# Moving one of the eight rotated query-times-state products of the linear attention from GpSimd to VectorE, with its semaphore counts

A Trainium2 kernel in raw Bass, reviewed for correctness before it was run.

## The reference

~~~python
import numpy as np
import jax
import jax.numpy as jnp
def _softmax(x, axis=-1):
    return jax.nn.softmax(x, axis=axis)
def _gelu(x):
    return jax.nn.gelu(x, approximate=True)
def _silu(x):
    return jax.nn.silu(x)
def _sigmoid(x):
    return jax.nn.sigmoid(x)
def _layernorm(x, axis=-1, eps=1e-05):
    m = jnp.mean(x, axis=axis, keepdims=True)
    v = jnp.var(x, axis=axis, keepdims=True)
    return (x - m) / jnp.sqrt(v + eps)
def _scatter_add(tgt, idx, src, axis=0):
    return tgt.at[idx].add(src)
def _segment_sum(src, seg, n):
    return jax.ops.segment_sum(src, seg, n)
kernel_name = 'mk_sandwich_d1_jaxref_r8_e312d3'
def setup_inputs(seed: int=0):
    np.random.seed(seed)
    _w = jnp.asarray
    def _L0_attn_setup():
        import jax, jax.numpy as jnp
        import numpy as np
        EPS_FEAT = 1.0 + 0.0001
        EPS_DEN = 1e-06
        def _linear_attention(x, W_qkv, b_qkv, W_out, b_out, num_heads=16):
            B, L, D = x.shape
            H = num_heads
            E = D // H
            qkv = x @ W_qkv + b_qkv
            q, k, v = jnp.split(qkv, 3, axis=-1)
            q = q.reshape(B, L, H, E)
            k = k.reshape(B, L, H, E)
            v = v.reshape(B, L, H, E)
            q = jax.nn.elu(q * E ** (-0.5)) + EPS_FEAT
            k = jax.nn.elu(k) + EPS_FEAT
            qL = jnp.moveaxis(q, 1, 0)
            kL = jnp.moveaxis(k, 1, 0)
            vL = jnp.moveaxis(v, 1, 0)
            kv0 = jnp.zeros((B, H, E, E), dtype=x.dtype)
            ks0 = jnp.zeros((B, H, E), dtype=x.dtype)
            def step(carry, qkv_t):
                kv_s, k_s = carry
                q_t, k_t, v_t = qkv_t
                kv_s = kv_s + jnp.einsum('bhe,bhf->bhef', k_t, v_t)
                k_s = k_s + k_t
                num = jnp.einsum('bhe,bhef->bhf', q_t, kv_s)
                den = jnp.einsum('bhe,bhe->bh', q_t, k_s)[..., None] + EPS_DEN
                return ((kv_s, k_s), num / den)
            _, out = jax.lax.scan(step, (kv0, ks0), (qL, kL, vL))
            out = jnp.moveaxis(out, 0, 1).reshape(B, L, D)
            return out @ W_out + b_out
        key = jax.random.key(seed)
        k1, k2, k3 = jax.random.split(key, 3)
        B, L, D = (4, 512, 128)
        x = jax.random.normal(k1, (B, L, D), dtype=jnp.float32)
        W_qkv = jax.random.normal(k2, (D, 3 * D), dtype=jnp.float32) / np.sqrt(D)
        b_qkv = jnp.zeros((3 * D,), dtype=jnp.float32)
        W_out = jax.random.normal(k3, (D, D), dtype=jnp.float32) / np.sqrt(D)
        b_out = jnp.zeros((D,), dtype=jnp.float32)
        return {'x': x, 'W_qkv': W_qkv, 'b_qkv': b_qkv, 'W_out': W_out, 'b_out': b_out}
    _L0_attn_in = _L0_attn_setup()
    def _L0_ffn_setup():
        import jax, jax.numpy as jnp
        import numpy as np
        import math
        N_EMBD = 128
        HIDDEN = 4 * N_EMBD
        N_EXPERTS = 8
        TOP_K = 2
        B, T = (4, 256)
        def new_gelu(x):
            c = math.sqrt(2.0 / math.pi)
            return 0.5 * x * (1.0 + jnp.tanh(c * (x + 0.044715 * x * x * x)))
        def _moe_forward(x, Wfc_s, bfc_s, Wproj_s, bproj_s, Wr, Wfc, bfc, Wproj, bproj):
            Bb, Tt, C = x.shape
            xf = x.reshape(Bb * Tt, C)
            N = Bb * Tt
            shared = new_gelu(xf @ Wfc_s + bfc_s) @ Wproj_s + bproj_s
            logits = xf @ Wr
            probs = jax.nn.softmax(logits, axis=-1)
            topk_p, topk_i = jax.lax.top_k(probs, TOP_K)
            topk_p = topk_p / jnp.sum(topk_p, axis=-1, keepdims=True)
            gate = jnp.zeros((N, N_EXPERTS), dtype=xf.dtype)
            gate = gate.at[jnp.arange(N)[:, None], topk_i].add(topk_p)
            routed = jnp.zeros_like(xf)
            for e in range(N_EXPERTS):
                h = new_gelu(xf @ Wfc[e] + bfc[e]) @ Wproj[e] + bproj[e]
                routed = routed + h * gate[:, e:e + 1]
            return (shared + routed).reshape(Bb, Tt, C)
        key = jax.random.key(seed)
        ks = jax.random.split(key, 10)
        s = 0.02
        return {'x': jax.random.normal(ks[0], (B, T, N_EMBD), dtype=jnp.float32), 'Wfc_s': jax.random.normal(ks[1], (N_EMBD, HIDDEN), dtype=jnp.float32) * s, 'bfc_s': jnp.zeros((HIDDEN,), dtype=jnp.float32), 'Wproj_s': jax.random.normal(ks[2], (HIDDEN, N_EMBD), dtype=jnp.float32) * s, 'bproj_s': jnp.zeros((N_EMBD,), dtype=jnp.float32), 'Wr': jax.random.normal(ks[3], (N_EMBD, N_EXPERTS), dtype=jnp.float32) * s, 'Wfc': jax.random.normal(ks[4], (N_EXPERTS, N_EMBD, HIDDEN), dtype=jnp.float32) * s, 'bfc': jnp.zeros((N_EXPERTS, HIDDEN), dtype=jnp.float32), 'Wproj': jax.random.normal(ks[5], (N_EXPERTS, HIDDEN, N_EMBD), dtype=jnp.float32) * s, 'bproj': jnp.zeros((N_EXPERTS, N_EMBD), dtype=jnp.float32)}
    _L0_ffn_in = _L0_ffn_setup()
    _d = {'L0_attn_x': _L0_attn_in['x'], 'L0_attn_W_qkv': _L0_attn_in['W_qkv'], 'L0_attn_b_qkv': _L0_attn_in['b_qkv'], 'L0_attn_W_out': _L0_attn_in['W_out'], 'L0_attn_b_out': _L0_attn_in['b_out'], 'L0_ffn_Wfc_s': _L0_ffn_in['Wfc_s'], 'L0_ffn_bfc_s': _L0_ffn_in['bfc_s'], 'L0_ffn_Wproj_s': _L0_ffn_in['Wproj_s'], 'L0_ffn_bproj_s': _L0_ffn_in['bproj_s'], 'L0_ffn_Wr': _L0_ffn_in['Wr'], 'L0_ffn_Wfc': _L0_ffn_in['Wfc'], 'L0_ffn_bfc': _L0_ffn_in['bfc'], 'L0_ffn_Wproj': _L0_ffn_in['Wproj'], 'L0_ffn_bproj': _L0_ffn_in['bproj']}
    _x0 = _d['L0_attn_x']
    _d['L0_attn_x'] = jax.random.normal(jax.random.fold_in(jax.random.key(seed), 1), (16, 256, 128), dtype=_x0.dtype)
    del _x0
    return _d
def reference(L0_attn_x, L0_attn_W_qkv, L0_attn_b_qkv, L0_attn_W_out, L0_attn_b_out, L0_ffn_Wfc_s, L0_ffn_bfc_s, L0_ffn_Wproj_s, L0_ffn_bproj_s, L0_ffn_Wr, L0_ffn_Wfc, L0_ffn_bfc, L0_ffn_Wproj, L0_ffn_bproj):
    def _L0_attn_ref(x, W_qkv, b_qkv, W_out, b_out):
        import jax, jax.numpy as jnp
        import numpy as np
        EPS_FEAT = 1.0 + 0.0001
        EPS_DEN = 1e-06
        def _linear_attention(x, W_qkv, b_qkv, W_out, b_out, num_heads=16):
            B, L, D = x.shape
            H = num_heads
            E = D // H
            qkv = x @ W_qkv + b_qkv
            q, k, v = jnp.split(qkv, 3, axis=-1)
            q = q.reshape(B, L, H, E)
            k = k.reshape(B, L, H, E)
            v = v.reshape(B, L, H, E)
            q = jax.nn.elu(q * E ** (-0.5)) + EPS_FEAT
            k = jax.nn.elu(k) + EPS_FEAT
            qL = jnp.moveaxis(q, 1, 0)
            kL = jnp.moveaxis(k, 1, 0)
            vL = jnp.moveaxis(v, 1, 0)
            kv0 = jnp.zeros((B, H, E, E), dtype=x.dtype)
            ks0 = jnp.zeros((B, H, E), dtype=x.dtype)
            def step(carry, qkv_t):
                kv_s, k_s = carry
                q_t, k_t, v_t = qkv_t
                kv_s = kv_s + jnp.einsum('bhe,bhf->bhef', k_t, v_t)
                k_s = k_s + k_t
                num = jnp.einsum('bhe,bhef->bhf', q_t, kv_s)
                den = jnp.einsum('bhe,bhe->bh', q_t, k_s)[..., None] + EPS_DEN
                return ((kv_s, k_s), num / den)
            _, out = jax.lax.scan(step, (kv0, ks0), (qL, kL, vL))
            out = jnp.moveaxis(out, 0, 1).reshape(B, L, D)
            return out @ W_out + b_out
        return _linear_attention(x, W_qkv, b_qkv, W_out, b_out)
    def _L0_ffn_ref(x, Wfc_s, bfc_s, Wproj_s, bproj_s, Wr, Wfc, bfc, Wproj, bproj):
        import jax, jax.numpy as jnp
        import numpy as np
        import math
        N_EMBD = 128
        HIDDEN = 4 * N_EMBD
        N_EXPERTS = 8
        TOP_K = 2
        B, T = (4, 256)
        def new_gelu(x):
            c = math.sqrt(2.0 / math.pi)
            return 0.5 * x * (1.0 + jnp.tanh(c * (x + 0.044715 * x * x * x)))
        def _moe_forward(x, Wfc_s, bfc_s, Wproj_s, bproj_s, Wr, Wfc, bfc, Wproj, bproj):
            Bb, Tt, C = x.shape
            xf = x.reshape(Bb * Tt, C)
            N = Bb * Tt
            shared = new_gelu(xf @ Wfc_s + bfc_s) @ Wproj_s + bproj_s
            logits = xf @ Wr
            probs = jax.nn.softmax(logits, axis=-1)
            topk_p, topk_i = jax.lax.top_k(probs, TOP_K)
            topk_p = topk_p / jnp.sum(topk_p, axis=-1, keepdims=True)
            gate = jnp.zeros((N, N_EXPERTS), dtype=xf.dtype)
            gate = gate.at[jnp.arange(N)[:, None], topk_i].add(topk_p)
            routed = jnp.zeros_like(xf)
            for e in range(N_EXPERTS):
                h = new_gelu(xf @ Wfc[e] + bfc[e]) @ Wproj[e] + bproj[e]
                routed = routed + h * gate[:, e:e + 1]
            return (shared + routed).reshape(Bb, Tt, C)
        return _moe_forward(x, Wfc_s, bfc_s, Wproj_s, bproj_s, Wr, Wfc, bfc, Wproj, bproj)
    x = L0_attn_x
    x = x + _layernorm(_L0_attn_ref(_layernorm(x, axis=-1), L0_attn_W_qkv, L0_attn_b_qkv, L0_attn_W_out, L0_attn_b_out), axis=-1)
    x = x + _layernorm(_L0_ffn_ref(_layernorm(x, axis=-1), L0_ffn_Wfc_s, L0_ffn_bfc_s, L0_ffn_Wproj_s, L0_ffn_bproj_s, L0_ffn_Wr, L0_ffn_Wfc, L0_ffn_bfc, L0_ffn_Wproj, L0_ffn_bproj), axis=-1)
    return x
_drawn_inputs = setup_inputs
def setup_inputs(seed=0):
    import zlib
    import numpy as np
    out = dict(_drawn_inputs(seed))
    spreads = {'L0_attn_b_qkv': (0.0, 0.1),
     'L0_attn_b_out': (0.0, 0.1),
     'L0_ffn_bfc_s': (0.0, 0.1),
     'L0_ffn_bproj_s': (0.0, 0.1),
     'L0_ffn_bfc': (0.0, 0.1),
     'L0_ffn_bproj': (0.0, 0.1)}
    factors = {}
    for name, (base, spread) in spreads.items():
        noise = np.random.default_rng([zlib.crc32(name.encode()), seed]).standard_normal(out[name].shape)
        drawn = base * np.exp(spread * noise) if base else spread * noise
        out[name] = jnp.asarray(drawn.astype(out[name].dtype))
    for name, factor in factors.items():
        out[name] = (out[name] * factor).astype(out[name].dtype)
    return out
~~~

## The kernel before

This version passed the check below.

Parts that the change does not touch are left out, as marked.

~~~python
import struct
from contextlib import ExitStack
import concourse.bass as bass
from concourse import mybir
ALU = mybir.AluOpType
ACT = mybir.ActivationFunctionType
F32 = mybir.dt.float32
BF16 = mybir.dt.bfloat16
F32R = mybir.dt.float32r
I32 = mybir.dt.int32
U32 = mybir.dt.uint32
AX_X = mybir.AxisListType.X
P = 128
D = 128
H, E = 16, 8
L = 256
TILES = 4
STEP = TILES * P
HID = 512
CH = HID // P
NE = 8
BLK = 256
FEAT_EPS = 1e-4
DEN_EPS = 1e-6
LN_EPS = 1e-5
# ... lines 26 to 32 left out
def sandwich_kernel(nc, x, w_qkv, b_qkv, w_out, b_out, wfc_s, bfc_s, wproj_s, bproj_s, wr, wfc, bfc, wproj,
# ... lines 34 to 36 left out
    TOKENS = x_rows.shape[0]
    NS = TOKENS // STEP
    NT = TOKENS // P
    PAIRS = 2 * TOKENS
    NB = PAIRS // BLK + NE - 1
    SPARE = NB - PAIRS // BLK
    COUNTED = NS - 3
    EARLY = -(-(2 * STEP * COUNTED - NE * (BLK - 1)) // BLK)
    LIST = TOKENS + BLK
    ROW = D + 1
    WROW = HID + CH * D + CH + D
    B1_AT = HID + CH * D
    B2_AT = B1_AT + CH
    PADS = NE + SPARE
    NBUF = 6
    FREE = 2
    CLOSED = 2 * NBUF - 1
    CLOSES_AT = 2 * NBUF + 1
    assert NE // 2 <= CLOSED + 1 <= CLOSES_AT <= EARLY
    LATE_SEGS = NS * NE + 1
    READY = [max(EARLY + NE, 2 * STEP * (g + 1) // BLK + NE - 1) for g in range(NS)]
    assert READY[NS - 1] == NB
    Y_AFTER = {26: 0, 27: 1, 28: 2, 30: 3, 34: 4, 38: 5}
    SHARED_FROM = 24
    lists = nc.dram_tensor("expert_lists", [NE * LIST + SPARE * BLK, ROW], F32).ap()
    results = nc.dram_tensor("expert_results", [PAIRS + PADS * BLK, D], F32).ap()
    packed = nc.dram_tensor("packed_weights", [NE, P, WROW], F32).ap()
    with ExitStack() as ctx:
        def sb(name, shape, dt=F32):
            return ctx.enter_context(nc.sbuf_tensor(name, shape, dt))
        def bank(name, shape, dt=F32):
            return ctx.enter_context(nc.psum_tensor(name, shape, dt))
        def sem(name):
            return ctx.enter_context(nc.semaphore(name))
# ... lines 71 to 87 left out
        Y = shared[:].rearrange("p (n t k d) -> p n t k d", n=NS, t=TILES, k=2)
# ... lines 89 to 108 left out
        NBIAS = NE * CH + CH
# ... lines 110 to 121 left out
        X = sb("X", [P, NT, D])
        SH = sb("SH", [P, NT, D])
# ... lines 124 to 146 left out
        SUMS = sb("SUMS", [P, E, STEP // L, L + 1])
        KV = SUMS[:, :, :, 1:]
        own = sb("own", [P, STEP // L, L // 2])
        vr = sb("vr", [P, E, STEP])
        KC = early(STEP)
        pden = early(STEP)
        rden = sb("rden", [P, TILES, H])
        rden8 = early(TILES, E, H)
        qn = early(STEP)
        Z = sb("Z", [P, E, STEP])
        squares = early(TILES, D)
# ... lines 158 to 207 left out
        HALVED = 3
# ... lines 209 to 219 left out
        def ps_lg(i):
            return (bS if isinstance(i, int) and i >= NS else bB)[:, 64:64 + TILES * NE]
        ps_cnt = bB[:, 64 + TILES * NE:64 + TILES * NE + COUNTED * NE]
        ps_all = bS[:, 0:NS * NE]
        turned = [[bB[0:1, k * P:(k + 1) * P] for k in range(2)],
                  [bS[0:1, (2 + k) * P:(3 + k) * P] for k in range(2)]]
        def ps_rank(i):
            return (bS if isinstance(i, int) and i >= NS else bH)[:, 128:128 + TILES * NE]
        blk_t = [bT[:, 0:BLK], bH[:, 0:BLK]]
        blk_h = [[bV[0], bV[1]], [bA, bB]]
        blk_y = [bO, bS]
        half_bank = [blk_y[(NB - HALVED) % 2], blk_y[(NB - HALVED + 1) % 2]]
        def y_bank(b, m):
            return bO if isinstance(b, int) and b == 3 else blk_y[m % 2]
        late_h = [bH, bV[1], bV[0], bB]
        pair_h = [bH, bV[1], bH, bV[1]]
# ... lines 236 to 238 left out
        names = """waited x_first x_second w_first w_rest bias_in rows_in b2_in bias_parts packed_w packed_b
            consts setup_pe setup_dve setup_act ln0_late k_copied k_eps
            ln0_mv ln0_st ve0_ready pow0_done ln0_rstd xn_first kv_last xn_ready t0_done xnt_ready q_mm k_mm v_mm q_read k_read v_ready qk_ready
            own_ready own_summed own_scaled z0_whole
            kv_prod kc_ready kv_sum p_ready den_done den_inv rden_ready exp_done qn_ready z0_ready z_ready z1_ready out_done
            b_summed y_squared root_steps ln1_rstd x1_ready sq_done ln2_rstd
            xn2_ready rows_ready t2_done xt2_ready
# ... lines 246 to 281 left out
        def evens(w):
            return w.rearrange("p s (m o) -> p s m o", o=2)[:, :, :, 0]
        def sums_at(d):
            part = SUMS[:, d]
            return bass.AP(part.tensor, part.offset, [part.ap[0], part.ap[1], [2, L // 2], [2, 2]])
        def by_twos(w):
            return w.rearrange("p (s m o) -> p s m o", s=STEP // L, o=2)
        def Xt(st, j):
# ... lines 290 to 303 left out
        def prods(st, n):
            return 3 * st + n - FREE if from_on(st, FREE) else 2 * st + n
        def lasts(st):
            return st + FREE if from_on(st, FREE) else 2 * st
        OWN_HIGH = (2, 3)
        def landing(g):
            if g < COUNTED:
                return s["scattered_odd" if g % 2 else "scattered_even"]
            return s["scattered_mid" if g == COUNTED else "scattered_late"]
        def set_free(eng, g):
            if g >= 2:
                eng.wait_ge(landing(g - 2), 16 * 2 * TILES * ((g - 2) // 2 + 1 if g - 2 < COUNTED else 1))
        def early_landed(eng):
            eng.wait_ge(s["scattered_even"], 16 * 2 * TILES * ((COUNTED + 1) // 2))
# ... lines 318 to 330 left out
        def _(sp):
# ... lines 332 to 363 left out
            sp.wait_ge(s["b2_in"], 16)
            sp.wait_ge(s["setup_dve"], 3)
            sp.dma_start(packed[:, :, B1_AT:WROW].rearrange("e p n -> p e n"), b12[:]).then_inc(s["packed_b"], 16)
            for e in range(0, NE, 2):
                pack(e)
                pack(e + 1)
                rotate(2 + e // 2)
                if e == 0:
                    sp.wait_ge(s["pads_ready"], 2)
                    sp.dma_start(lists[NE * LIST:, :].rearrange("(c p) n -> p c n", p=P),
                                 pads[:, NE:PADS, :, :].rearrange("p a c n -> p (a c) n")
                                 ).then_inc(s["spare_in"], 16)
            for st in range(2 + NE // 2, NS):
                rotate(st)
            sp.wait_ge(s["spare_in"], 16)
            sp.wait_ge(s["table_ready"], 1)
            sp.wait_ge(s["packed_w"], 16 * 2 * NE)
            sp.wait_ge(s["packed_b"], 16)
            def lists_closed():
                sp.wait_ge(s["tails_in"], 16 * NE)
                early_landed(sp)
                sp.wait_ge(s["scattered_mid"], 16 * 2 * TILES)
                sp.wait_ge(s["scattered_late"], 16 * 2 * TILES * (NS - COUNTED - 1))
                sp.wait_ge(s["table_ready"], 2)
            def load_weights(b, n):
                who = sp.value_load(table[0:1, bass.ds(b, 1)], min_val=0, max_val=NE - 1)
                if from_on(b, NBUF):
                    sp.wait_ge(s["blk_yr"], b - NBUF + 1)
                    alone(sp)
                if isinstance(b, int) and b == 0:
                    sp.wait_ge(s["z0_ready"], NS)
                    sp.wait_ge(s["z1_ready"], 2 * NS)
                if isinstance(b, int) and b in (1, 2):
                    sp.wait_ge(s["z_ready"], 3 * (NS - 1) + b + 1)
                if isinstance(b, int) and b == NBUF // 2:
                    sp.wait_ge(s["out_done"], NS)
                sp.dma_start(wb[n], packed[bass.ds(who, 1), :, :].rearrange("e p n -> p (e n)")
                             ).then_inc(wb_in[n], 16)
            def load_rows(b, n):
                at = sp.value_load(table[0:1, bass.ds(b + NB, 1)], min_val=0,
                                   max_val=NE * LIST + (SPARE - 1) * BLK)
                sp.dma_start(xb[n][:], lists[bass.ds(at, BLK), :].rearrange("(c p) n -> p c n", p=P)
                             ).then_inc(xb_in[n], 16)
            def load_block(b, n, turn):
                if isinstance(b, int) and b == CLOSES_AT:
                    lists_closed()
                if isinstance(b, int) and b == 0:
                    early_landed(sp)
                    load_rows(0, 0)
                    load_rows(1, 1)
                load_weights(b, n)
                if not isinstance(b, int) or b > 1:
                    load_rows(b, n)
                if CLOSED - NE // 2 < b <= CLOSED:
                    close_list(sp, b - 1 - CLOSED + NE // 2)
            def results_written(blocks):
                for n in range(NBUF):
                    sp.wait_ge(blk_scat[n], 32 * ((blocks - n + NBUF - 1) // NBUF))
            def results_in(g):
                results_written(READY[g])
                if g >= NS // 2:
                    sp.wait_ge(y_in[g % (NS // 2)], 16)
                sp.dma_start(Y[:, g].rearrange("p t k d -> p t (k d)"),
# ... lines 427 to 454 left out
        def _(pool):
# ... lines 456 to 572 left out
            AT_END = 5
# ... lines 574 to 593 left out
            def last_pairs(i):
                pool.wait_ge(s["k_copied"], i + 3)
                if from_on(i, 1):
                    pool.wait_ge(s["z_ready"], 3 * i)
                for pair in range(3 if from_on(i, FREE) else 2, 4):
                    pool.wait_ge(vr_in[pair], 64 * (i + 1))
                    g.tensor_tensor(KV[:, 2 * pair:2 * pair + 2], pair_of_seqs(keys),
                                    vr[:, 2 * pair:2 * pair + 2].rearrange("p a (s l) -> p a s l", l=L), ALU.mult
                                    ).then_inc(s["kv_last"], 1)
            def zeds_of_first():
                for part in (2, 3):
                    pool.wait_ge(s["kv_sum"], part + 1)
                    pool.wait_ge(s["z_ready"], part - 1)
                    for d in (2 * part, 2 * part + 1):
                        ins = g.tensor_tensor(by_twos(Z[:, d]), sums_at(d), by_twos(qn[:]), ALU.mult)
                    ins.then_inc(s["z_ready"], 1)
            def rest_of_input(i):
# ... lines 611 to 623 left out
            def iteration(i, head, tail, nxt, routed):
                if isinstance(i, int) and i == 1:
                    last_pairs(1)
                if tail:
                    inv_std1(i)
                if isinstance(i, int) and i == 0:
                    inv_std0_early()
                if isinstance(i, int) and i == 1:
                    rest_of_weights()
                if isinstance(i, int) and i == 0:
                    means_late()
                if head and not (isinstance(i, int) and i == 1):
                    last_pairs(i)
                if head and routed:
                    route_gaps(i)
                    route_chosen(i)
                if i >= 3:
                    scatters(i - 1, AT_END, 2 * TILES)
                if head:
                    pool.wait_ge(s["kv_sum"], 4 * i + 1)
                    pool.wait_ge(s["qn_copied"], i + 1)
                    if from_on(i, 1):
                        pool.wait_ge(s["out_done"], i)
                    g.tensor_tensor(by_twos(Z[:, 0]), sums_at(0), by_twos(qn[:]), ALU.mult).then_inc(s["z0_ready"], 1)
                if not head:
                    scatters(i, 0, 1)
                    inv_std2(i)
                if head:
                    g.tensor_tensor(by_twos(Z[:, 1]), sums_at(1), by_twos(qn[:]), ALU.mult).then_inc(s["z1_ready"], 1)
                if tail and head:
                    inv_std2(i)
                if head:
                    pool.wait_ge(s["kv_sum"], 4 * i + 2)
                    g.tensor_tensor(by_twos(Z[:, 2]), sums_at(2), by_twos(qn[:]), ALU.mult).then_inc(s["z1_ready"], 1)
                if head and routed:
                    route_placed(i)
                if isinstance(i, int) and i == 0:
                    zeds_of_first()
                if isinstance(i, int) and i == 1:
                    inv_std0_late()
                    fill_pads()
                if head and routed:
                    scatters(i, 0, 2)
                if head and tail:
                    rest_of_input(i)
                if head and routed:
                    scatters(i, 2, AT_END)
                if not head:
                    scatters(i, 1, 2 * TILES)
            all_iterations(pool, iteration)
            def scatter_block(b, n, turn):
                if isinstance(b, int) and b == 2:
                    scatters(NS + 1, 0, 2 * TILES)
                last = isinstance(b, int) and b >= NB - HALVED
                if last:
                    pool.wait_ge(s["half_yr"], b + 1 - NB + HALVED)
                else:
                    pool.wait_ge(s["blk_yr"], b + 1)
                    alone(pool)
                for c in range(2):
                    if last and c:
                        pool.wait_ge(s["blk_yr"], b + 1)
                    g.indirect_dma_start(
                        out=results,
                        out_offset=bass.IndirectOffsetOnAxis(ap=yrow[n][:, c], axis=0),
# ... lines 689 to 702 left out
            ROOTS_AFTER = {28: 0, 32: 1}
# ... lines 704 to 709 left out
        def _(act):
# ... lines 711 to 717 left out
            def normal(which, dst, src, ready, count, total=None):
                act.wait_ge(s[f"ln{which}_rstd"], count)
                alone(act)
                for j in range(TILES):
                    ins = a.activation(dst(j), src(j), ACT.Identity, bias=shift[:, which, j:j + 1],
                                       scale=rstd[:, which, j:j + 1],
                                       accum_out=None if total is None else total[:, j:j + 1])
                ins.then_inc(s[ready], 1)
            def col(w, st, j):
                return w[:, TILES * st + j:TILES * st + j + 1] if isinstance(st, int) else \
                    w[:, bass.ds(TILES * st + j, 1)]
            def ln0_apply(st):
                act.wait_ge(s["ln0_rstd"], 3 if from_on(st, 4) else 2)
                act.wait_ge(s["t0_done"], st)
                alone(act)
# ... lines 733 to 755 left out
                for j in range(TILES):
                    ins = a.activation(squares[:, j], bO[:, j * D:(j + 1) * D], ACT.Square, scale=D ** -0.5,
                                       accum_out=var_y[:, j:j + 1])
                ins.then_inc(s["y_squared"], 1)
            def squares_of_x1(i):
                act.wait_ge(s["x1_ready"], i)
                for j in range(TILES):
                    ins = a.activation(squares[:, j], Xt(i - 1, j), ACT.Square, scale=D ** -0.5,
                                       bias=col(neg_mean_scaled, i - 1, j), accum_out=sq2[:, j:j + 1])
                ins.then_inc(s["sq_done"], 1)
            def rows_to_project(st, again):
                act.wait_ge(s["t0_done"], st + 1)
                if again:
                    act.wait_ge(s["v_mm"], st)
                a.activation(xn_t[:], bT[:], ACT.Copy).then_inc(s["xnt_ready"], 1)
            def k_maps(st):
                act.wait_ge(s["k_mm"], st + 1)
                act.wait_ge(s["kv_last"], lasts(st))
                act.wait_ge(s["own_ready"], st)
                a.activation(r_qk[:, 1], bB[:], ACT.Relu, bias=bk_col)
                act.wait_ge(s["v_ready"], st + 1)
                a.activation(bE[:], bB[:], ACT.Exp, bias=bk_col).then_inc(s["k_read"], 1)
            def q_maps(st):
                act.wait_ge(s["q_mm"], st + 1)
                act.wait_ge(s["qk_ready"], 2 * st)
                a.activation(e_qk[:, 0], bA[:], ACT.Exp, bias=bq_scaled[:], scale=E ** -0.5)
                a.activation(r_qk[:, 0], bA[:], ACT.Relu, bias=bq_scaled[:],
                             scale=E ** -0.5).then_inc(s["q_read"], 1)
            def copy_queries(st):
                act.wait_ge(s["qn_ready"], st + 1)
                if from_on(st, 1):
                    act.wait_ge(s["z1_ready"], 2 * st)
                if isinstance(st, int) and st == 1:
                    act.wait_ge(s["z_ready"], 3)
                a.activation(qn[:], bK[:], ACT.Copy).then_inc(s["qn_copied"], 1)
            def v_rows(st, again):
                act.wait_ge(s["v_mm"], st + 1)
                if again:
                    act.wait_ge(s["own_scaled"], st)
                    act.wait_ge(s["kv_prod"], prods(st, 0))
                    if isinstance(st, int) and st == 1:
                        for pair in (2, 3):
                            act.wait_ge(vr_in[pair], 64)
                    else:
                        act.wait_ge(s["kv_last"], lasts(st))
                a.activation(vr[:, 0], (bV[1] if again else bH)[:], ACT.Identity, bias=bv_col).then_inc(s["v_ready"], 1)
            def first_maps():
                act.wait_ge(s["setup_dve"], 2)
                act.wait_ge(s["k_mm"], 1)
                a.activation(e_qk[:, 1], bB[:], ACT.Exp, bias=bk_col).then_inc(s["k_copied"], 1)
                a.activation(r_qk[:, 1], bB[:], ACT.Relu, bias=bk_col).then_inc(s["k_read"], 1)
                v_rows(0, False)
                act.wait_ge(s["q_mm"], 1)
                a.activation(e_qk[:, 0], bA[:], ACT.Exp, bias=bq_scaled[:], scale=E ** -0.5)
                a.activation(r_qk[:, 0], bA[:], ACT.Relu, bias=bq_scaled[:],
                             scale=E ** -0.5).then_inc(s["q_read"], 1)
            def copy_keys(st):
                act.wait_ge(s["kv_prod"], prods(st, 2))
                a.activation(keys, bK[:], ACT.Copy).then_inc(s["k_copied"], 1)
            def setup_weights():
                act.wait_ge(s["setup_pe"], 3)
                for half, bank in enumerate((bO, bV[1])):
                    ins = a.activation(wout_rot[:, 4 * half:4 * half + 4],
# ... lines 819 to 856 left out
            def second_input(i, bank=bT):
                act.wait_ge(s["t2_done"], i)
                a.activation(xt2[:], bank[:], ACT.Copy).then_inc(s["xt2_ready"], 1)
            def iteration(i, head, tail, nxt, routed):
                if not head:
                    gelu_table()
                    squares_of_y(i)
# ... lines 864 to 866 left out
                if routed:
# ... lines 868 to 873 left out
                    a.activation(lg[:], ps_lg(i).rearrange("p (t e) -> p t e", t=TILES), ACT.Copy
                                 ).then_inc(s["lg_read"], 1)
                if head and from_on(i, 1):
                    copy_keys(i)
                if tail:
# ... lines 879 to 923 left out
            def step(b, n, turn):
                at = b if isinstance(b, int) else -1
                if (not isinstance(b, int) or b < NB) and b not in OWN_HIGH:
                    act.wait_ge(wb_in[n], 16 * turn(0) + 16)
# ... lines 928 to 967 left out
            NORM_AT = {32: (0, (0, 1)), 33: (0, (2, 3)), 34: (1, (0, 1)), 35: (1, (2, 3)), 37: (2, (0, 1)),
                       38: (2, (2, 3)), 39: (3, (0, 1, 2, 3))}
            ENDS_FROM = 5
# ... lines 971 to 994 left out
        def _(pe):
# ... lines 996 to 1065 left out
                    pe.wait_ge(s["gelu_done"], CH * st)
                hi, lo = [part[:, c * P:(c + 1) * P] for part in (w1s_hi, w1s_lo)]
                if c == 0:
                    pe.wait_ge(s["xt2_high"], st + 1)
                t.matmul(bank[:], hi, xt2_hi[:], start=True, stop=False)
                t.matmul(bank[:], lo, xt2_hi[:], start=False, stop=False)
                if c == 0:
                    pe.wait_ge(s["xt2_lo"], st + 1)
                t.matmul(bank[:], hi, xt2_lo[:], start=False, stop=True).then_inc(s["fc_done"], 1)
            def proj(st, c):
                pe.wait_ge(s["gelu_done"], CH * st + c + 1)
                for j in range(TILES):
                    ins = t.matmul(bA[:, j * D:(j + 1) * D], hs[:, c, j * P:(j + 1) * P], w2s_sb[:, c],
                                   start=False, stop=True, skip_group_check=True)
                if c == CH - 1:
                    ins.then_inc(s["sh_done"], 1)
            def k_plus_eps(st):
                pe.wait_ge(s["k_read"], st + 1)
                t.matmul(bE[:], ones3[:], feat3[:].broadcast_to([P, STEP]), start=False, stop=True,
                         skip_group_check=True).then_inc(s["k_eps"], 1)
            def proj_bias(st):
                if isinstance(st, int) and st + 2 < NS or not isinstance(st, int):
                    pe.wait_ge(s["q_read"], st + 3)
                if from_on(st, 1):
                    pe.wait_ge(s["sh_read"], st)
                add_bias(bA, 1)
            def own_sums(st):
                pe.wait_ge(s["own_ready"], st + 1)
                t.matmul(bS[:, 0:STEP // 2], same_head[:].rearrange("p e h -> p (e h)"),
                         own[:].rearrange("p s m -> p (s m)"), start=True, stop=True).then_inc(s["own_summed"], 1)
            def out_part(st, part):
                if part in (0, 1):
                    pe.wait_ge(s["z1_ready"], 2 * st + part + 1)
                if 0 < part < 5:
                    pe.wait_ge(s["z_ready"], 3 * st + min(part, 3))
                if part == 2:
                    pe.wait_ge(s["z0_whole"], st + 1)
                for d in ((1,), (2, 3), (0,), (4, 5), (6,), (7,))[part]:
                    for j in range(TILES):
                        ins = t.matmul(bO[:, j * D:(j + 1) * D], Z[:, d, j * P:(j + 1) * P], wout_rot[:, d],
                                       start=False, stop=True, skip_group_check=True)
                if part == 5:
                    ins.then_inc(s["out_done"], 1)
            def logits(i):
                if isinstance(i, int) and i == NS:
                    pe.wait_ge(s["z0_whole"], NS)
                elif isinstance(i, int) and i > NS:
                    pe.wait_ge(s["acc_ready"], i - 2)
                else:
                    pe.wait_ge(s["k_read"], i + 1)
                if isinstance(i, int) and i == NS - 1:
                    pe.wait_ge(s["acc_ready"], COUNTED)
                    for j in range(TILES):
                        t.matmul(ps_cnt.rearrange("p (g e) -> p g e", e=NE), ones_bf[:],
                                 acc_all[:, 1:COUNTED + 1, j], start=(j == 0), stop=True, skip_group_check=True)
                for j in range(TILES):
                    ins = t.matmul(ps_lg(i)[:, j * NE:(j + 1) * NE], xt2[:, j * P:(j + 1) * P], wr_sb[:],
                                   start=True, stop=True)
                ins.then_inc(s["lg_done"], 1)
            def ranks(i):
                pe.wait_ge(s["chosen_ready"], i - 1)
                rk = ps_rank(i).rearrange("p (t e) -> p t e", t=TILES)
                t.matmul(ps_rank(i), before[:], chosen[:].rearrange("p t e -> p (t e)"), start=True,
                         stop=False, skip_group_check=True)
# ... lines 1130 to 1145 left out
            def table_turned(n, free, count):
# ... lines 1147 to 1150 left out
                ins.then_inc(s["tab_turned"], 1)
            def iteration(i, head, tail, nxt, routed):
                again = from_on(i, 1)
                ga = from_on(i, 3)
                if isinstance(i, int) and i == 2:
                    pe.wait_ge(s["w_rest"], 48)
                    pe.wait_ge(s["w1s_lo"], 1)
                if not head:
                    pe.wait_ge(s["xt2_ready"], i - 1)
                    logits(i)
# ... lines 1161 to 1175 left out
                if routed:
# ... lines 1177 to 1183 left out
                    fc(i - 2, 1, ga, pair_h[1])
                if head:
                    pe.wait_ge(s["k_read"], i + 1)
                    pe.wait_ge(s["p_ready"], i + 1)
# ... lines 1188 to 1204 left out
                if routed:
                    proj(i - 2, 0)
                if head:
                    pe.wait_ge(s["rden_ready"], i + 1)
                    for j in range(TILES):
# ... lines 1210 to 1212 left out
                if routed:
# ... lines 1214 to 1216 left out
                    proj(i - 2, 3)
                if head:
                    own_sums(i)
                if nxt:
                    project(i + 1)
                if again:
                    pe.wait_ge(s["x1_ready"], i)
                else:
                    pe.wait_ge(s["setup_act"], 2)
                add_bias(bO, 0)
                if isinstance(i, int) and i == 1:
                    warm_up(12)
                if head and not nxt:
                    table_turned(0, s["qn_ready"], NS)
                if not nxt:
# ... lines 1232 to 1277 left out
            def second_layer(b, n):
# ... lines 1279 to 1291 left out
                for r in range(2):
                    if halves and r:
                        pe.wait_ge(s["blk_yr"], b - 2)
                    if halves and r == 0 and b - 2 > NB - HALVED:
                        pe.wait_ge(s["half_yr"], b - 2 - NB + HALVED)
                    bank_y = half_bank[r] if halves else y_bank(b, m)
                    for c in range(CH):
                        ins = t.matmul(bank_y[:, r * D:(r + 1) * D], hb[m % 2][:, c, r * P:(r + 1) * P],
# ... lines 1300 to 1304 left out
            def step(b, n, turn):
                at = b if isinstance(b, int) else -1
                if at == 2:
                    first_layer(b, n, turn)
# ... lines 1309 to 1357 left out
        def _(dve):
# ... lines 1359 to 1386 left out
            v.tensor_copy(bqkv_rows[:], bqkv_raw[:].rearrange("r (h e) -> r e h", h=H)
                          ).then_inc(s["setup_dve"], 1)
            v.tensor_reduce(head_ones[:], ident[:].rearrange("p (e h) -> p h e", e=E), AX_X, ALU.add)
            dve.wait_ge(s["rows_in"], 32)
            v.tensor_reduce(neg_mean_b[:], bias_raw[:, 0], AX_X, ALU.add).then_inc(s["b_summed"], 1)
            dve.wait_ge(s["setup_pe"], 1)
            v.tensor_copy(bias_cols[:], bS[:, 0:NBIAS])
            v.tensor_copy(bkv_col[:], bS[:, 65:67])
            v.tensor_scalar(bq_scaled[:], bS[:, 64:65], E ** -0.5, None, ALU.mult).then_inc(s["setup_dve"], 1)
            dve.wait_ge(s["setup_dve"], 2)
            v.tensor_copy(b12[:, :, 0:CH], bias_cols[:, 0:NE * CH].rearrange("p (e c) -> p e c", e=NE))
            dve.wait_ge(s["setup_pe"], 2)
            for half in range(2):
                ins = v.tensor_copy(wout_t[:, half], bO[:, 0:D].rearrange("p (h e) -> p e h", h=H))
            ins.then_inc(s["setup_dve"], 1)
            dve.wait_ge(s["x_second"], 16)
            ln0_sums(1)
            dve.wait_ge(x_in[0], 16)
            ln0_sums(2)
            ln0_sums(3)
            for st in range(1, 4):
                ln0_mean_var(st)
            v.tensor_reduce(same_head[:], ident[:].rearrange("p (e h) -> p h e", e=E).unsqueeze(1)
                            .broadcast_to([P, E, H, E]), AX_X, ALU.add)
            links = [0]
            def link(ins):
                links[0] += 1
                ins.then_inc(s["tab"], 1)
                dve.wait_ge(s["tab"], links[0])
            def prod(i, pair):
                if pair == 0 and from_on(i, 1):
                    dve.wait_ge(s["z1_ready"], 2 * i)
                if pair == 1 and isinstance(i, int) and i == 1:
                    dve.wait_ge(s["z_ready"], 1)
                if pair == 2:
                    dve.wait_ge(s["k_copied"], i + 3)
                dve.wait_ge(vr_in[pair], (64 if pair else 32) * (i + 1))
                v.tensor_tensor(KV[:, 2 * pair:2 * pair + 2], pair_of_seqs(bK[:]),
                                vr[:, 2 * pair:2 * pair + 2].rearrange("p a (s l) -> p a s l", l=L), ALU.mult
                                ).then_inc(s["kv_prod"], 1)
            def sums(i, part):
                if part == 3 or part == 2 and not from_on(i, FREE):
                    dve.wait_ge(s["kv_last"], lasts(i) + (1 if from_on(i, FREE) else part - 1))
                else:
                    dve.wait_ge(s["kv_prod"], prods(i, part + 1))
                for d in (2 * part, 2 * part + 1):
                    for q in range(STEP // L):
                        two = KV[:, d, q].rearrange("p (m o) -> p o m", o=2)
                        ins = v.tensor_tensor_scan(two[:, 1], two[:, 0], two[:, 1], 0.0, ALU.add, ALU.add)
                ins.then_inc(s["kv_sum"], 1)
            def own_terms(i):
                dve.wait_ge(s["qn_copied"], i + 1)
                v.tensor_tensor(own[:], evens(seqs(qn[:])), evens(seqs(keys)), ALU.mult).then_inc(s["own_ready"], 1)
            def own_values(i):
                dve.wait_ge(s["own_summed"], i + 1)
                v.tensor_tensor(own[:], ps_own, evens(seqs(vr[:, 0])), ALU.mult).then_inc(s["own_scaled"], 1)
            def own_added(i):
                dve.wait_ge(s["own_scaled"], i + 1)
                dve.wait_ge(s["z0_ready"], i + 1)
                v.tensor_tensor(evens(seqs(Z[:, 0])), evens(seqs(Z[:, 0])), own[:], ALU.add).then_inc(s["z0_whole"], 1)
            def zed(i, part):
                dve.wait_ge(s["kv_sum"], 4 * i + part + 1)
                if part == 1:
                    dve.wait_ge(s["qn_copied"], i + 1)
                for d in range(2 * part if part > 1 else 3, 2 * part + 2):
                    ins = v.tensor_tensor(by_twos(Z[:, d]), sums_at(d), by_twos(bK[:]), ALU.mult)
                ins.then_inc(s["z_ready"], 1)
            def logits_in(i):
                dve.wait_ge(s["lg_done"], i - 1)
                v.tensor_copy(lg[:], ps_lg(i).rearrange("p (t e) -> p t e", t=TILES)).then_inc(s["lg_read"], 1)
            def route_top(i):
                dve.wait_ge(s["lg_read"], i - 1)
                if from_on(i, 3):
                    dve.wait_ge(s["idx_ready"], i - 2)
                alone(dve)
                for j in range(TILES):
                    v.max(top[:, j], lg[:, j]).then_inc(s["top_ready"], 1)
            def route_index(i):
                dve.wait_ge(s["top_ready"], 2 * TILES * (i - 2) + TILES)
                alone(dve)
                for j in range(TILES):
                    v.max_index(topi[:, j], top[:, j], lg[:, j]).then_inc(s["top_ready"], 1)
            def route_gaps(i):
                g = gap[:, bass.ds(TILES * (i - 2), TILES)]
                v.tensor_tensor(g, top[:, :, 1], top[:, :, 0], ALU.subtract).then_inc(s["idx_ready"], 1)
            def route_hot(i):
                dve.wait_ge(s["top_ready"], 2 * TILES * (i - 1))
                v.tensor_tensor(onehot[:], topi[:, :, 0:2].rearrange("p t k -> p k t").unsqueeze(3)
                                .broadcast_to([P, 2, TILES, NE]),
                                iota8[:].unsqueeze(1).unsqueeze(1).broadcast_to([P, 2, TILES, NE]),
                                ALU.is_equal).then_inc(s["hot_ready"], 1)
            def route_chosen(i):
                dve.wait_ge(s["hot_ready"], i - 1)
                if from_on(i, 3):
                    dve.wait_ge(s["rank_done"], i - 2)
                v.tensor_tensor(chosen[:], onehot[:, 0], onehot[:, 1], ALU.add).then_inc(s["chosen_ready"], 1)
# ... lines 1483 to 1508 left out
            HALF = BLK / 2 - 0.5
            ROUND = 1.5 * 2 ** 23
            NE_SEGS = COUNTED * NE
            N_SEGS = NS * NE
# ... lines 1513 to 1595 left out
            def rows_high(b, n):
# ... lines 1597 to 1599 left out
                v.tensor_copy(x_hi[n % 2][:], blk_t[n % 2]).then_inc(s["blk_xhi"], 1)
            def iteration(i, head, tail, nxt, routed):
                again = from_on(i, 1)
                tabled = head and not nxt
                if not head:
                    for part in (logits_in, route_top, route_index, route_gaps, route_hot):
                        part(i)
# ... lines 1607 to 1612 left out
                    return
                if head and not again:
                    dve.wait_ge(s["k_copied"], 1)
                    v.tensor_scalar(e_qk[:, 1], e_qk[:, 1], 1.0, FEAT_EPS, ALU.min, ALU.add
# ... lines 1617 to 1625 left out
                    dve.wait_ge(s["qk_ready"], 2)
                elif head:
                    dve.wait_ge(s["q_read"], i + 1)
                    v.scalar_tensor_tensor(out=q0[:], in0=e_qk[:, 0], scalar=1.0, in1=r_qk[:, 0],
                                           op0=ALU.min, op1=ALU.add).then_inc(s["qk_ready"], 1)
                    dve.wait_ge(s["k_eps"], i)
                    if isinstance(i, int) and i == 1:
                        dve.wait_ge(s["qn_copied"], 1)
                        dve.wait_ge(s["z_ready"], 1)
                    else:
                        dve.wait_ge(s["z_ready"], 3 * i)
                    v.scalar_tensor_tensor(out=bK[:], in0=bE[:], scalar=1.0 + FEAT_EPS, in1=r_qk[:, 1],
                                           op0=ALU.min, op1=ALU.add).then_inc(s["qk_ready"], 1)
                    dve.wait_ge(s["qk_ready"], 2 * i + 2)
                    v.tensor_tensor_scan(KC[:], keep[:], bK[:], 0.0, ALU.mult,
                                         ALU.add).then_inc(s["kc_ready"], 1)
                if head:
                    dve.wait_ge(s["kc_ready"], i + 1)
                    if again:
# ... lines 1645 to 1668 left out
                if tabled:
                    early_table(5)
                if head:
                    dve.wait_ge(s["den_done"], i + 1)
                    if again:
# ... lines 1674 to 1715 left out
            DIAG_FROM = 9
            LATE = 5
# ... lines 1718 to 1730 left out
            def gated(g, k, tiles=range(TILES)):
                if k == 0:
                    dve.wait_ge(y_in[g % (NS // 2)], 16 * (g // (NS // 2) + 1))
                    dve.wait_ge(s["sh_read"], NS - 1)
                else:
                    dve.wait_ge(s["fin_gate"], 2 * g + 1)
                for j in tiles:
# ... lines 1738 to 1764 left out
            GATED_AT = {25: 0, 27: 1, 29: 2, 31: 3, 33: 4, 37: 5}
            MOMENTS_AT = {26: 0, 28: 1, 30: 2, 32: 3, 34: 4, 38: 5}
            NORMED_AT = {35: 0, 36: 1}
            def step(b, n, turn):
# ... lines 1769 to 1791 left out
                if from_on(b, 2):
                    m = (n - 2) % NBUF
                    halves = isinstance(b, int) and b - 2 >= NB - HALVED
                    if halves:
                        dve.wait_ge(s["half_mm2"], b - 1 - NB + HALVED)
                    else:
                        dve.wait_ge(s["blk_mm2"], b - 1)
                    if from_on(b, NBUF + 2):
# ... lines 1800 to 1802 left out
                    if halves:
# ... lines 1804 to 1806 left out
                        v.tensor_tensor(yb[m][:, 1], half_bank[1][:, D:2 * D], wb[m][:, B2_AT:WROW],
                                        ALU.add).then_inc(s["blk_yr"], 1)
                    else:
                        v.tensor_tensor(yb[m][:], y_bank(b, m)[:, 0:2 * D].rearrange("p (r d) -> p r d", r=2),
                                        wb[m][:, B2_AT:WROW].unsqueeze(1).broadcast_to([P, 2, D]),
# ... lines 1812 to 1862 left out
_INS = ['L0_attn_x', 'L0_attn_W_qkv', 'L0_attn_b_qkv', 'L0_attn_W_out', 'L0_attn_b_out', 'L0_ffn_Wfc_s',
        'L0_ffn_bfc_s', 'L0_ffn_Wproj_s', 'L0_ffn_bproj_s', 'L0_ffn_Wr', 'L0_ffn_Wfc', 'L0_ffn_bfc',
        'L0_ffn_Wproj', 'L0_ffn_bproj']
def kernel(**inputs):
# ... lines 1867 to 1872 left out
    for name in _INS:
        a = _np.ascontiguousarray(inputs[name])
        arrays[f"in_{name}"] = a
        args.append(nc.dram_tensor(f"in_{name}", a.shape, _mybir.dt.from_np(a.dtype), kind="ExternalInput").ap())
    shape = inputs['L0_attn_x'].shape
    args.append(nc.dram_tensor("out_0", shape, _mybir.dt.float32, kind="ExternalOutput").ap())
# ... lines 1879 to 1882 left out
~~~

## The change

The attention part forms eight products `Z[:, d]` of prefix sums and normalised queries, shared between GpSimd and VectorE. This version takes `Z[:, 2]` away from GpSimd and computes it in VectorE's `zed(i, 1)`, next to `Z[:, 3]`, reading the queries from the PSUM bank `bK` instead of the SBUF copy `qn`. GpSimd then raises `z1_ready` once per step instead of twice, and every wait on that semaphore is rescaled. `copy_queries` also gains a wait on `own_ready` before it overwrites `qn`.

~~~diff
--- before.py
+++ after.py
@@ -391,9 +391,9 @@
                     sp.wait_ge(s["blk_yr"], b - NBUF + 1)
                     alone(sp)
                 if isinstance(b, int) and b == 0:
                     sp.wait_ge(s["z0_ready"], NS)
-                    sp.wait_ge(s["z1_ready"], 2 * NS)
+                    sp.wait_ge(s["z1_ready"], NS)
                 if isinstance(b, int) and b in (1, 2):
                     sp.wait_ge(s["z_ready"], 3 * (NS - 1) + b + 1)
                 if isinstance(b, int) and b == NBUF // 2:
                     sp.wait_ge(s["out_done"], NS)
@@ -651,11 +651,8 @@
                 if head:
                     g.tensor_tensor(by_twos(Z[:, 1]), sums_at(1), by_twos(qn[:]), ALU.mult).then_inc(s["z1_ready"], 1)
                 if tail and head:
                     inv_std2(i)
-                if head:
-                    pool.wait_ge(s["kv_sum"], 4 * i + 2)
-                    g.tensor_tensor(by_twos(Z[:, 2]), sums_at(2), by_twos(qn[:]), ALU.mult).then_inc(s["z1_ready"], 1)
                 if head and routed:
                     route_placed(i)
                 if isinstance(i, int) and i == 0:
                     zeds_of_first()
@@ -783,9 +780,10 @@
                              scale=E ** -0.5).then_inc(s["q_read"], 1)
             def copy_queries(st):
                 act.wait_ge(s["qn_ready"], st + 1)
                 if from_on(st, 1):
-                    act.wait_ge(s["z1_ready"], 2 * st)
+                    act.wait_ge(s["z1_ready"], st)
+                    act.wait_ge(s["own_ready"], st)
                 if isinstance(st, int) and st == 1:
                     act.wait_ge(s["z_ready"], 3)
                 a.activation(qn[:], bK[:], ACT.Copy).then_inc(s["qn_copied"], 1)
             def v_rows(st, again):
@@ -1093,10 +1091,10 @@
                 pe.wait_ge(s["own_ready"], st + 1)
                 t.matmul(bS[:, 0:STEP // 2], same_head[:].rearrange("p e h -> p (e h)"),
                          own[:].rearrange("p s m -> p (s m)"), start=True, stop=True).then_inc(s["own_summed"], 1)
             def out_part(st, part):
-                if part in (0, 1):
-                    pe.wait_ge(s["z1_ready"], 2 * st + part + 1)
+                if part == 0:
+                    pe.wait_ge(s["z1_ready"], st + 1)
                 if 0 < part < 5:
                     pe.wait_ge(s["z_ready"], 3 * st + min(part, 3))
                 if part == 2:
                     pe.wait_ge(s["z0_whole"], st + 1)
@@ -1414,9 +1412,9 @@
                 ins.then_inc(s["tab"], 1)
                 dve.wait_ge(s["tab"], links[0])
             def prod(i, pair):
                 if pair == 0 and from_on(i, 1):
-                    dve.wait_ge(s["z1_ready"], 2 * i)
+                    dve.wait_ge(s["z1_ready"], i)
                 if pair == 1 and isinstance(i, int) and i == 1:
                     dve.wait_ge(s["z_ready"], 1)
                 if pair == 2:
                     dve.wait_ge(s["k_copied"], i + 3)
@@ -1447,9 +1445,9 @@
             def zed(i, part):
                 dve.wait_ge(s["kv_sum"], 4 * i + part + 1)
                 if part == 1:
                     dve.wait_ge(s["qn_copied"], i + 1)
-                for d in range(2 * part if part > 1 else 3, 2 * part + 2):
+                for d in (2 * part, 2 * part + 1):
                     ins = v.tensor_tensor(by_twos(Z[:, d]), sums_at(d), by_twos(bK[:]), ALU.mult)
                 ins.then_inc(s["z_ready"], 1)
             def logits_in(i):
                 dve.wait_ge(s["lg_done"], i - 1)
~~~

## The check

The check is the build for the chip, then a run in the instruction-level simulator with its race detector on. The run must end, and the outputs must be finite and agree with the reference within bounds. The ways it can end:

A. it passes
B. a data race: two accesses to the same memory (SBUF, PSUM or DRAM) that nothing orders, a PSUM bank conflict among them
C. a semaphore race: a wait that different increments can meet, or an increment or clear that is not ordered with a wait and can change what the wait sees
D. deadlock or hang: instructions wait on each other for ever, whether the build finds the cycle, the simulator stops, or the run times out
E. NaN or inf turns up in an output or on the way
F. wrong values: finite, but they differ from the reference by more than the check allows
G. a read of memory that was never written or still holds another tile's data, or an access out of bounds
H. the build refuses the kernel: no space, an operand or instruction that the hardware rules do not allow, or a check of the builder such as low-precision accumulation
I. the chip stops the program with an error

## The review, before the run

**Counts.** NS = 4096/512 = 8. GpSimd now raises `z1_ready` once per head iteration, 8 in all. The visible waits match:
- `out_part` part 0 waits for `st + 1`.
- `prod` pair 0 waits for `i`.
- `copy_queries` waits for `st`.
- SP waits for `NS`.

None of these exceeds what the producer reaches. `z_ready` still rises three times per step. No new wait cycle appears: `own_ready >= st` is met by VectorE's previous iteration.

**Z[:, 2] into the matmul.** Part 1 reads d = 2 and 3 after `z_ready >= 3*st + 1`. That increment sits on the d = 3 product, which VectorE issues after d = 2. Safe.

**Z[:, 2] overwritten in the next step.** PE reads d = 2 just before d = 3 in the same part. Whatever already protected VectorE's write of `Z[:, 3]` therefore protects `Z[:, 2]`.

**bK.** `zed(i, 1)` waits for `qn_copied >= i + 1`, so ScalarE has finished its read of the bank. The next write of `bK` waits for `z_ready` (`3 * i`, or 1 at i = 1). There is one PSUM input per instruction, and the values equal `qn`. Safe.

**qn.** The remaining readers are GpSimd's d = 0 and 1, `own_terms`, and `zeds_of_first` at step 0. They are covered by `z1_ready`, `own_ready` and `z_ready >= 3`.

**KV[:, 2:4] rewritten by `prod(i, 1)`.** The reader is now VectorE itself, and `z_ready` is waited for beforehand. Pair 0 needs only GpSimd's d = 0 and 1, which `z1_ready >= i` gives.

**Least trusted place: SP's `load_weights` at b = 0.**
- Its waits are evidently guards on reused memory. They start with `z0_ready` and `z1_ready`, go on to `z_ready` for b = 1 and 2, and end with `out_done` for b = 3.
- WROW = 512 + 512 + 4 + 128 = 1156 floats. One `SUMS[:, d]` is 2 × 257 = 514 floats.
- If `wb[0..2]` lie in `SUMS` from its start, `wb[0]` is [0, 1156), `wb[1]` is [1156, 2312) and `wb[2]` is [2312, 3468).
- The d = 2 slice of `SUMS` is [1028, 1542), so `wb[0]` covers d = 0, d = 1 and the first 128 floats of d = 2.
- The old guards fit this exactly. `z1_ready >= 2 * NS` meant that GpSimd's d = 2 read was over. `z_ready >= 3*(NS-1)+2` covers d = 3 and 4 for `wb[1]`, and one more covers d = 5 and 6 for `wb[2]`.

After the change, `z1_ready >= NS` proves only that the d = 1 product is done. The d = 2 read now belongs to VectorE and is reported by `z_ready >= 3*(NS-1)+1`, which SP does not await before the b = 0 load. GpSimd's `kv_sum >= 4*i + 2` wait is gone too, so SP no longer learns through it that VectorE's scan of d = 2 has finished.

The weight DMA can therefore overwrite sums that VectorE is still reading. The b = 1 wait comes after the b = 0 DMA has been issued and cannot help.

**What could still order it.** SP waits for `table_ready >= 1`. If VectorE raises that after `zed(7, 1)`, program order closes the gap. On PE, `table_turned` follows `own_sums` but comes without any wait on `z_ready`. The separate waits for b = 1 and 2 suggest that the table is ready before the later zeds. Neither the placement of the table copy nor the definition of `wb` is shown, so this remains the main doubt.

**Rest.** Shapes and dtypes match those of d = 3. No new storage or uninitialised read appears. The numerics are the same products in fp32.

Chances: A 0.37, B 0.54, C 0.02, D 0.03, E 0.005, F 0.02, G 0.005, H 0.01, I 0.00.

Forecast: B

## The result

The version failed with a data race.

~~~text
RaceCondition: Single-core race (core 0)
WRITE(SUMS) without proper synchronization with prior op READ(SUMS) which is DVE instruction #416, but this WRITE is only synchronized with DVE instructions through #409. The current op is SDMA packets on HWDGE queue of SP (qSPDynamicHW) engines 0,1,2,3,4,5,6,7,8,9,10,11,12,13,14,15 (#143 on engine 0).
Prior Instruction I-6120 : DVE TensorTensor wait:S[qn_copied]>=8 out=[dt.float32@Z_set+1024:[[4096, 128], [1, 512]]] in=[dt.float32@SUMS_set+1028:[[4112, 128], [257, 2], [2, 128], [2, 2]], dt.float32@bV0_set:[[512, 128], [1, 512]]] op=AluOpType.mult 
Current Instruction I-262 :  SP DMACopy out=[dt.float32@SUMS_set:[[4112, 128], [1, 1156]], R64[SP_bcreg0_lo:SP_bcreg0_hi]] in=[dt.float32@packed_weights_set:R[SP_tmp_260][[1156, 128], [1, 1156]], R64[SP_bcreg0_lo:SP_bcreg0_hi]] queue=qSPDynamicHW mode=Copy oob_is_err=True cce_op=AluOpType.bypass single_packet=False ant_dge_precooked=True  update:S[wb_in0]+=16
~~~

## The repair

A later version passed the same check. Against the failing version:

~~~diff
--- before.py
+++ after.py
@@ -387,18 +387,19 @@
                 sp.wait_ge(s["table_ready"], 2)
             def load_weights(b, n):
                 who = sp.value_load(table[0:1, bass.ds(b, 1)], min_val=0, max_val=NE - 1)
                 if from_on(b, NBUF):
                     sp.wait_ge(s["blk_yr"], b - NBUF + 1)
                     alone(sp)
                 if isinstance(b, int) and b == 0:
                     sp.wait_ge(s["z0_ready"], NS)
                     sp.wait_ge(s["z1_ready"], NS)
+                    sp.wait_ge(s["z_ready"], 3 * (NS - 1) + 1)
                 if isinstance(b, int) and b in (1, 2):
                     sp.wait_ge(s["z_ready"], 3 * (NS - 1) + b + 1)
                 if isinstance(b, int) and b == NBUF // 2:
                     sp.wait_ge(s["out_done"], NS)
                 sp.dma_start(wb[n], packed[bass.ds(who, 1), :, :].rearrange("e p n -> p (e n)")
                              ).then_inc(wb_in[n], 16)
             def load_rows(b, n):
                 at = sp.value_load(table[0:1, bass.ds(b + NB, 1)], min_val=0,
                                    max_val=NE * LIST + (SPARE - 1) * BLK)
~~~

## Why

The fault is a reuse guard that kept its place after the read it guarded had moved to another engine.

In `load_weights`, the load for block 0 writes 1156 floats per partition into `SUMS`. The tool message shows this as `out=[dt.float32@SUMS_set:[[4112, 128], [1, 1156]]`, starting at offset 0. One `SUMS[:, d]` holds 2 × 257 = 514 floats, so the write covers d = 0 in [0, 514), d = 1 in [514, 1028) and the first 128 floats of d = 2, [1028, 1156).

Before the change GpSimd formed all three products that read that range. The d = 2 product was its second increment of `z1_ready` in each step, so `sp.wait_ge(s["z1_ready"], 2 * NS)`, or 16, told SP that the last step's d = 2 read was over.

The change moved that product into VectorE's `zed(i, 1)` by `for d in (2 * part, 2 * part + 1):` and lowered SP's wait to `sp.wait_ge(s["z1_ready"], NS)`, or 8. The number is right for the semaphore, which GpSimd now raises eight times. Its meaning has shrunk: the eighth increment says only that the last d = 1 product on GpSimd has finished. The deleted GpSimd wait `pool.wait_ge(s["kv_sum"], 4 * i + 2)` had also tied SP indirectly to VectorE's scan of d = 2, and that link went with it.

The last d = 2 read now reports through `z_ready`. At step 7, `zed(7, 1)` brings `z_ready` to 3 × 7 + 1 = 22. In `load_weights` SP waits for `z_ready` only at b = 1 and b = 2, for 23 and 24, after the b = 0 transfer has been issued.

The message names this pair. The prior read waits for `S[qn_copied]>=8`, which is `i + 1` with i = 7. It writes `Z_set+1024` (2 × 512, so d = 2) and reads `SUMS_set+1028` (2 × 514). Its pattern takes even offsets from 1028 up to 1284 for the first sequence, so 1028 to 1154 fall inside the DMA's range. The read is DVE instruction #416, while SP's waits order the write only after #409.

The repair adds one line at b = 0: `sp.wait_ge(s["z_ready"], 3 * (NS - 1) + 1)`. That value, 22, can be reached only through the increment on the d = 3 product of `zed(7, 1)`, which VectorE issues after the d = 2 product. It also follows the scans of d = 2 and 3, since `zed` waits for `kv_sum` at `4 * i + part + 1`. This is a real order between the read and the overwrite, so it cures the race rather than hiding it.

It is the only line of the repair, and the repaired version passed. The other rescaled waits (`out_part`, `prod`, `copy_queries`) and the new `own_ready` wait stand unchanged in the passing version and have nothing to do with the failure.

The evidence does not settle which of SP's waits gave the order through #409. `table_ready`, and `z0_ready` by way of GpSimd's `kv_sum` wait, are both candidates. The evidence also does not show whether the scans of d = 2 lay beyond #409, because the tool reports only one pair.

## On a chip

It could do harm on a chip: DMA and engines reach SBUF through separate ports, and the Trainium skill's architecture overview calls unsynchronised access to the same memory a real hazard. If the expert weights landed before VectorE read the start of d = 2, part of `Z[:, 2]` for the last step would be built from weights and would reach the output projection without any error. How often timing would let that happen is not shown by any run.

## The review in hindsight

The review named the fault and chose the right letter. The deciding step was to ask what each value proves rather than only whether the counts balance: "`z1_ready >= NS` proves only that the d = 1 product is done." It also worked out that 1156 floats reach 128 floats into d = 2 and that SP does not await the `z_ready` value 3*(NS-1)+1 before the b = 0 load. The repair adds exactly that value.

Two premises were open and marked as such: that `wb[0]` starts at the beginning of `SUMS`, and that `table_ready` does not come after `zed(7, 1)`. The message confirms the first by its output address and rules out any rescue by `table_ready`, since the write is ordered only after DVE #409.

One small step was left out. The review compared ranges but did not check that the strided pattern of `sums_at` touches the shared 128 floats. From its step of 2 and its start at the slice's offset, the code shows that it does.

## What to carry to other kernels

When a read moves from one engine to another, find every later overwrite of the buffer it reads and ask which semaphore now reports that read. Rescaling the old semaphore's threshold keeps the counts balanced but does not carry the guarantee over. Where a DMA reuses memory, work out its byte range against the slices of the old tensor, since a transfer that ends part-way into a slice still has to wait for the readers and writers of the shared part, on every engine that has one. A wait that stands after the issue of the transfer does not protect that transfer.
